# A change to a kernel

A Trainium2 kernel in raw Bass for eight cores. Each change is traced through the code before it is run; then its result is given, and at the end why.

## The inputs

The reference program's inputs, by name, type and shape, before any split over the cores:

~~~text
L0_attn_hidden_states: float32 [8, 2048, 2048]
L0_attn_slope_rate: float32 [16, 1, 1]
L0_attn_w_qkv: float32 [6144, 2048]
L0_attn_w_gate: float32 [2048, 2048]
L0_attn_w_out: float32 [2048, 2048]
L0_attn_norm_w: float32 [2048]
L0_ffn_pweight: float32 [2048, 2048, 4]
L0_ffn_nweight: float32 [2048, 2048, 4]
L0_ffn_exps: float32 [4]
L0_ffn_bexps: float32 [4]
L0_ffn_mask_weight: float32 [4]
L0_ffn_scale: float32 [1]
L0_ffn_pbias: float32 [2048, 4]
L0_ffn_nbias: float32 [2048, 4]
L0_ffn_biasscale: float32 [1]
~~~

## The kernel

This version passes the check below. Parts that the changes do not touch are left out, as marked.

~~~python
import contextlib
import numpy as np
import concourse.bass as bass
import concourse.mybir as mybir
from concourse.bass_utils import run_bass_kernel_spmd
F32 = mybir.dt.float32
BF16 = mybir.dt.bfloat16
I32 = mybir.dt.int32
AF = mybir.ActivationFunctionType
ALU = mybir.AluOpType
NCORES = 8
T = 2048
D = 2048
NH = 16
HD = 128
NTT = T // 128
NFC = D // 128
NTG = T // 512
NBITS = 4
NW = 5
NX = 5
NHEADG = NH * 16
NG = NFC * NTG
_CO = {}
_off = 0
for _name, _w in [("id", 128), ("rampq", 128), ("idx", 128), ("tri", 128), ("rampk", 1),
                  ("slope", NH), ("pb2", NH * NBITS), ("nb2", NH * NBITS), ("exps", NBITS),
                  ("mw", NBITS), ("bexps", NBITS), ("scale", 1), ("bscale", 1)]:
# ... lines 29 to 75 stand in the diff
        order[G + 2].append(("wc", u, 0))
        order[G + 3].append(("wc", u, 1))
    for g in range(NTG):
        order[NHEADG + 6].append(("rb", g, 0))
    return order, pieces
def build_program():
    nc = bass.Bass("TRN2", target_bir_lowering=False)
    def din(name, shape):
# ... lines 84 to 90 stand in the diff
    normw_ap = din("normw", (128, NH))
    outT_ap = nc.dram_tensor("outT", [D, T], F32, kind="ExternalOutput").ap()
    wffn_dram = nc.dram_tensor("wffn_scr", [NFC, 128, NFC * 128], BF16, kind="Internal").ap()
    es = contextlib.ExitStack()
    def sb(stack, name, shape, dtype):
        return stack.enter_context(nc.sbuf_tensor(name, list(shape), dtype))
    def ps(name):
        return es.enter_context(nc.psum_tensor(name, [128, 512], F32))
    pP = [ps(f"pP{i}") for i in range(3)]
    pTR = es.enter_context(nc.psum_tensor("pTR", [128, 1024], BF16))
    pKV = ps("pKV")
    pSC = ps("pSC")
    pO = ps("pO")
    pSS = ps("pSS")
    pX = [pO[:].bitcast(BF16), pSS[:].bitcast(BF16)]
    pRB = [pKV, pSC, pO, pKV]
    id_bf = sb(es, "id_bf", (128, 128), BF16)
    ones_w = sb(es, "ones_w", (128, 224), BF16)
    biasW = sb(es, "biasW", (128, NFC), F32)
    normw = sb(es, "normw_sb", (128, NH), F32)
    kdec = sb(es, "kdec", (128, NH), F32)
    bd = sb(es, "bd", (128, NH), F32)
# ... lines 113 to 149 stand in the diff
    sT = [sb(esH, f"sT{i}", (128, 512), BF16) for i in range(2)]
    kv_f = sb(esH, "kv_f", (128, 512), F32)
    sq = [sb(esH, f"sq{i}", (128, 512), BF16) for i in range(2)]
    esH.close()
    esD = contextlib.ExitStack()
    xT_fc = [sb(esD, f"xT_fc{i}", (128, T), F32) for i in range(2)]
    g_t = [sb(esD, f"g_t{i}", (128, 512), BF16) for i in range(2 * NTG)]
# ... lines 157 to 160 left out
    rsq_rep = sb(esD, "rsq_rep", (128, T), F32)
    s1 = [sb(esD, f"s1_{i}", (128, 512), F32) for i in range(2)]
    outb = [sb(esD, f"outb{i}", (128, 512), F32) for i in range(4)]
    esD.close()
    def cc(name):
        a, b = _CO[name]
        return csb[:, a:b]
    semstack = contextlib.ExitStack()
    def sem(name):
# ... lines 170 to 175 stand in the diff
    d_pn = [sem(f"d_pn{i}") for i in range(2)]
    d_wst = [sem(f"d_wst{i}") for i in range(2)]
    d_xT = [sem(f"d_xT{i}") for i in range(2)]
    d_out = [sem(f"d_out{i}") for i in range(4)]
    pe_x = sem("pe_x")
    pe_proj = sem("pe_proj")
    pe_tr = sem("pe_tr")
    pe_kv = sem("pe_kv")
    pe_sc = sem("pe_sc")
    pe_o = sem("pe_o")
    pe_ss = sem("pe_ss")
    pe_rb = sem("pe_rb")
    v_own = sem("v_own")
    v_id = sem("v_id")
# ... lines 190 to 195 stand in the diff
    v_kvb = sem("v_kvb")
    v_sT = sem("v_sT")
    v_q = sem("v_q")
    v_gate = sem("v_gate")
    v_og = sem("v_og")
    v_w = sem("v_w")
    v_ry = sem("v_ry")
    v_rsq = sem("v_rsq")
# ... lines 204 to 209 stand in the diff
    a_xev = sem("a_xev")
    a_proj = sem("a_proj")
    a_sq = sem("a_sq")
    a_pn = sem("a_pn")
    a_rb = sem("a_rb")
    a_rt = sem("a_rt")
    order, pieces = make_order()
# ... lines 217 to 234 stand in the diff
            if tt > 0:
                e.wait_ge(a_xev, 2 * tt)
            for half in range(2):
                for s in range(8):
                    fc = half * 8 + s
# ... lines 240 to 272 stand in the diff
                    j = 4 * c + i
                    r = e.matmul(pSC[:, i * 128:(i + 1) * 128], k_dim[:, j * 128:(j + 1) * 128],
                                 q_dim[:, j * 128:(j + 1) * 128], start=True, stop=True)
# ... lines 276 to 281 stand in the diff
                    e.wait_ge(v_og, 4 * h + c)
                for i in range(4):
                    j = 4 * c + i
# ... lines 285 to 291 stand in the diff
                e.wait_ge(a_sq, 4 * h + c + 1)
# ... lines 293 to 330 stand in the diff
                    if a == 0:
                        e.wait_ge(v_rsq, 1)
                    if a == 3:
                        e.wait_ge(a_rb, 1)
                    e.matmul(pRB[a][:], sel_f[:, a * 128:(a + 1) * 128], rv[:],
                             start=True, stop=True).then_inc(pe_rb, 1)
    def vector_program(e):
        own = [0]
        def mark(i):
            own[0] += 1
            i.then_inc(v_own, 1)
        def settle():
            e.wait_ge(v_own, own[0])
        def token_stats(tt):
            e.wait_ge(d_x[tt % NX], 16 * (tt // NX + 1))
            for p in range(4):
                i = e.bn_stats(out=bns[:, tt * 24 + 6 * p:tt * 24 + 6 * p + 6],
# ... lines 348 to 376 stand in the diff
                            scalar1=mv[:, 2 * tt:2 * tt + 1], scalar2=r_c[:, tt:tt + 1],
# ... lines 378 to 393 stand in the diff
                    e.wait_ge(v_kvb, n)
                last = 3 if c < 3 else 2
                for i in range(last + 1):
                    if c == 0 and i == 0:
                        r = e.tensor_copy(out=kv_f[:, 0:128], in_=pKV[:, 0:128])
                    else:
                        p = (i + 3) % 4
                        if i > 0:
                            settle()
# ... lines 403 to 413 left out
            elif kind == "sc":
                e.wait_ge(pe_sc, n + 1)
                e.tensor_tensor(out=sT[c % 2][:].rearrange("p (j m) -> p j m", m=128),
                                in0=pSC[:].rearrange("p (j m) -> p j m", m=128),
                                in1=mask_all[:, h * 128:(h + 1) * 128].unsqueeze(1).broadcast_to(
                                    [128, 4, 128]), op=ALU.mult).then_inc(v_sT, 1)
                qv = q_dim[:, c * 512:(c + 1) * 512].rearrange("p (j m) -> p j m", m=128)
                e.tensor_tensor(out=qv, in0=qv,
                                in1=qdec_all[:, h * 128:(h + 1) * 128].unsqueeze(1).broadcast_to(
                                    [128, 4, 128]), op=ALU.mult).then_inc(v_q, 1)
            elif kind == "o":
                e.wait_ge(a_sq, n + 1)
                e.wait_ge(v_gate, n + 1)
                e.scalar_tensor_tensor(out=O_sb[:, h * T + c * 512:h * T + (c + 1) * 512], in0=pO[:],
                                       scalar=normw[:, h:h + 1], in1=gate[:, c * 512:(c + 1) * 512],
                                       op0=ALU.mult, op1=ALU.mult).then_inc(v_og, 1)
        def weight_piece(u, part):
            b = u % 2
            if part == 0:
                e.wait_ge(a_pn, 2 * u + 2)
                mark(e.tensor_sub(out=pnr[b][:, 0:2048], in0=pnr[b][:, 0:2048],
                                  in1=pnr[b][:, 2048:4096]))
                settle()
                mark(e.tensor_scalar_mul(out=wacc[:], in0=pnr[b][:, 0:512], scalar1=cpos[:, 0:1]))
                settle()
                mark(e.scalar_tensor_tensor(out=wacc[:], in0=pnr[b][:, 512:1024], scalar=cpos[:, 1:2],
                                            in1=wacc[:], op0=ALU.mult, op1=ALU.add))
                return
            settle()
            mark(e.scalar_tensor_tensor(out=wacc[:], in0=pnr[b][:, 1024:1536], scalar=cpos[:, 2:3],
                                        in1=wacc[:], op0=ALU.mult, op1=ALU.add))
            settle()
            if u >= 2:
# ... lines 447 to 459 stand in the diff
        settle()
        mark(e.tensor_scalar_mul(out=bacc[:], in0=btr[:, 0, :], scalar1=bx[:, 0:1]))
        for n in range(1, NBITS):
            settle()
            mark(e.scalar_tensor_tensor(out=bacc[:], in0=btr[:, n, :], scalar=bx[:, n:n + 1],
                                        in1=bacc[:], op0=ALU.mult, op1=ALU.add))
# ... lines 466 to 530 stand in the diff
                    e.wait_ge(pe_o, 4 * NH)
                    mark(e.memset(sel_f[:], 0.0))
                    settle()
                    for g in range(NTG):
                        e.memset(sel_f[32 * g:32 * g + 1, g * 128:(g + 1) * 128], 1.0)
                    e.tensor_scalar(out=ry[:], in0=pSS[:], scalar1=1.0 / D, scalar2=1e-6,
                                    op0=ALU.mult, op1=ALU.add).then_inc(v_ry, 1)
                    e.wait_ge(a_rt, 1)
                    mark(e.reciprocal(out=rv[:], in_=rt[:]))
                    settle()
                    mark(e.tensor_mul(out=rt[:], in0=rv[:], in1=rv[:]))
                    settle()
                    mark(e.tensor_mul(out=rt[:], in0=rt[:], in1=ry[:]))
                    settle()
                    mark(e.tensor_scalar(out=rt[:], in0=rt[:], scalar1=-0.5, scalar2=1.5,
# ... lines 546 to 553 stand in the diff
            for kind, a, b in order[G]:
                if kind == "wc":
                    weight_piece(a, b)
    def scalar_program(e):
        def x_evict(tt):
            xv = xnT[:].rearrange("p (c t) -> p c t", t=T)
            for half in range(2):
                e.wait_ge(pe_x, 2 * tt + half + 1)
                e.copy(out=xv[:, half * 8:(half + 1) * 8, tt * 128:(tt + 1) * 128],
                       in_=pX[half].rearrange("p (s t) -> p s t", t=128)).then_inc(a_xev, 1)
        e.wait_ge(v_ramp, 1)
        for h in range(NH):
            e.activation(out=qdec_all[:, h * 128:(h + 1) * 128], in_=cc("rampq"), func=AF.Exp,
                         scale=nslope[:, h:h + 1])
            e.activation(out=mask_all[:, h * 128:(h + 1) * 128], in_=cc("idx"), func=AF.Exp,
                         scale=nslope[:, h:h + 1])
        e.activation(out=kdec[:], in_=krel[:], func=AF.Exp, scale=-1.0)
        e.activation(out=bd[:], in_=cc("slope"), func=AF.Exp, scale=-128.0).then_inc(a_dec, 1)
# ... lines 572 to 605 stand in the diff
                elif kind == "o":
                    n = 4 * a + b
                    e.wait_ge(pe_o, n + 1)
                    if n >= 2:
                        e.wait_ge(pe_ss, n - 1)
                    e.activation(out=sq[b % 2][:], in_=pO[:], func=AF.Square).then_inc(a_sq, 1)
                elif kind == "ss" and a == NH - 1 and b == 3:
                    e.wait_ge(v_ry, 1)
                    e.activation(out=rt[:], in_=ry[:], func=AF.Sqrt).then_inc(a_rt, 1)
                elif kind == "wt":
                    if b == 0:
                        e.wait_ge(d_pn[a % 2], 16 * (a // 2 + 1))
                    half = pnr[a % 2][:, b * 2048:(b + 1) * 2048]
                    e.activation(out=half, in_=half, func=AF.Tanh, scale=0.5).then_inc(a_pn, 1)
                elif kind == "rb":
                    e.wait_ge(pe_rb, a + 1)
                    e.copy(out=rsq_rep[:, a * 512:(a + 1) * 512], in_=pRB[a][:]).then_inc(a_rb, 1)
    def sync_program(e):
        def spill(u):
            e.wait_ge(v_w, u + 1)
# ... lines 626 to 633 stand in the diff
        def load_xT(fc):
            e.dma_start(out=xT_fc[fc % 2][:],
                        in_=xT_ap[fc * 128:(fc + 1) * 128, :]).then_inc(d_xT[fc % 2], 16)
        e.dma_start(out=csb[:], in_=consts_ap).then_inc(d_cst, 16)
        for tt in range(NTT):
            if tt >= NX:
                e.wait_ge(v_xn, tt - NX + 1)
            e.dma_start(out=xtile[tt % NX][:],
                        in_=x_ap[tt * 128:(tt + 1) * 128, :]).then_inc(d_x[tt % NX], 16)
            if tt == 3:
                e.dma_start(out=normw[:], in_=normw_ap).then_inc(d_nw, 16)
# ... lines 645 to 653 stand in the diff
        for fc in range(NFC):
            for tg in range(NTG):
                gi = 4 * fc + tg
                e.wait_ge(v_fin, gi + 1)
                e.dma_start(out=outT_ap[fc * 128:(fc + 1) * 128, tg * 512:(tg + 1) * 512],
                            in_=outb[gi % 4][:]).then_inc(d_out[gi % 4], 16)
            if fc + 2 < NFC:
                load_xT(fc + 2)
            if fc + 3 < NFC:
                load_ffn(fc + 3)
        for i in range(4):
# ... lines 665 to 684 stand in the diff
                    load_piece(u + 2)
    with nc.Block() as block:
        @block.tensor
        def _(e):
            tensor_program(e)
        @block.vector
        def _(e):
            vector_program(e)
        @block.scalar
        def _(e):
            scalar_program(e)
        @block.sync
        def _(e):
            sync_program(e)
        @block.gpsimd
        def _(e):
# ... lines 701 to 704 left out
def host_inputs(inputs):
    def arr(name):
        return np.asarray(inputs[name], dtype=np.float32)
    x = arr("L0_attn_hidden_states")
    slope = arr("L0_attn_slope_rate").reshape(NH)
    w_qkv = arr("L0_attn_w_qkv").reshape(NH, 3, HD, NFC, 128)
    w_gate = arr("L0_attn_w_gate").reshape(NH, 1, HD, NFC, 128)
# ... lines 712 to 715 left out
    C = np.ascontiguousarray
# ... lines 717 to 720 left out
    p = np.arange(128, dtype=np.float32).reshape(128, 1)
    m = np.arange(128, dtype=np.float32).reshape(1, 128)
    setc("id", np.eye(128, dtype=np.float32))
    setc("rampq", m + 1.0)
    setc("idx", np.maximum(m - p, 0.0))
    setc("tri", (m >= p).astype(np.float32))
    setc("rampk", 127.0 - p)
    setc("slope", slope.reshape(1, NH))
    setc("pb2", arr("L0_ffn_pbias").reshape(NH, 128, NBITS).transpose(1, 0, 2).reshape(128, NH * NBITS))
    setc("nb2", arr("L0_ffn_nbias").reshape(NH, 128, NBITS).transpose(1, 0, 2).reshape(128, NH * NBITS))
    setc("exps", arr("L0_ffn_exps").reshape(1, NBITS))
    setc("mw", arr("L0_ffn_mask_weight").reshape(1, NBITS))
# ... lines 733 to 745 stand in the diff
        "normw": C(norm_w.reshape(NH, 128).T),
    }
    in_maps = []
    for c in range(NCORES):
        im = dict(shared)
        im["x"] = C(x[c])
        im["xT"] = C(x[c].T)
        in_maps.append(im)
# ... lines 754 to 760 left out
~~~

## The check

Each version is built for the chip and then run in the instruction-level simulator with its race detector on. The run must end, and the outputs must be finite and agree with the reference within bounds. A version can fail by a data race, a semaphore race, a deadlock, NaN or inf, wrong values, a read of memory that it has not written, or a refusal by the build. The simulator fills memory that was never written with NaN and refuses most reads of bytes that still belong to an earlier tile.

## Change 1, to the kernel above

~~~diff
--- before.py
+++ after.py
@@ -29,47 +29,71 @@
     _CO[_name] = (_off, _off + _w)
     _off += _w
 CW = _off
-def head_group(G):
-    h, s = G // 16, G % 16
-    return (h, s // 4, s % 4) if h else (0, s % 4, s // 4)
-def group_of(h, sel, tg):
-    return 16 * h + 4 * sel + tg if h else 4 * tg + sel
-def slab_done(w):
-    return 13 + w if w < 4 else 4 * (w + 1)
-def out_slab(w):
-    b = w - 64
-    if b == 0 or (b % 2 == 1 and b < 31):
-        return ("F", (b + 1) // 2)
-    return ("O", 15 if b == 31 else b // 2 - 1)
-def out_group(G):
-    kind, fc = out_slab(G // 4)
-    return (kind, fc, G % 4)
-def ffn_slab(fc):
-    return 64 + max(2 * fc - 1, 0)
+def make_groups():
+    groups = []
+    for tg in range(NTG):
+        groups += [("v", 0, 4 * tg + i) for i in range(4)]
+        groups += [(kind, 0, tg) for kind in ("k", "q", "gate")]
+    for h in range(1, NH):
+        groups += [("k", h, tg) for tg in range(NTG)]
+        if h % 4 == 0:
+            groups += [("v", h, tt) for tt in range(NTT)]
+        groups += [(kind, h, tg) for kind in ("q", "gate") for tg in range(NTG)]
+    groups += [("F", 0, tg) for tg in range(NTG)]
+    for fc in range(NFC):
+        if fc + 1 < NFC:
+            groups += [("F", fc + 1, tg) for tg in range(NTG)]
+        groups += [("O", fc, tg) for tg in range(NTG)]
+    return groups
+GROUPS = make_groups()
+INDEX = {g: G for G, g in enumerate(GROUPS)}
+def make_slabs():
+    slabs = []
+    for kind, h, i in GROUPS:
+        if i == 0:
+            if kind != "v":
+                slabs.append((kind, h, 0, INDEX[kind, h, NTG - 1]))
+            elif h > 0:
+                slabs += [("v", h, part, INDEX["v", h, NTT - 1]) for part in range(4)]
+    return slabs
+SLABS = make_slabs()
+SLAB_OF = {slab[:3]: w for w, slab in enumerate(SLABS)}
+BASE = [0 if h == 0 else INDEX["k", h, 0] for h in range(NH)]
 def is_ffn(w):
-    return w >= 64 and out_slab(w)[0] == "F"
+    return SLABS[w][0] == "F"
 def nth_in_slot(w):
     return sum(1 for v in range(w % NW, w + 1, NW) if is_ffn(v) == is_ffn(w))
 def make_order():
-    order = {G: [] for G in range(NHEADG + 8 * NFC)}
-    for G in range(12):
-        order[G].append(("x", G + 4, 0))
+    order = {G: [] for G in range(len(GROUPS))}
+    for tt in range(2, NTT):
+        order[INDEX["v", 0, tt] - 2].append(("x", tt, 0))
     place = []
     for h in range(NH):
-        b = 16 * h
         if h == 0:
-            at = dict(k=(6, 14), v=(7, 15), kv=(9, 10, 16, 17), sc=(9, 10, 13, 15),
-                      o=(12, 13, 18, 19), ss=(14, 15, 20, 21))
+            at = dict(k=(13, 27), kv=(15, 16, 28, 29), sc=(16, 17, 25, 29), o=(23, 24, 30, 31),
+                      ss=(25, 26, 32, 33))
+        elif h % 4 == 0:
+            at = dict(k=(2, 4), kv=(10, 14, 18, 22), sc=(23, 24, 25, 26), o=(25, 26, 27, 28),
+                      ss=(27, 28, 29, 30))
         else:
-            at = dict(k=(2, 4), v=(6, 8), kv=(9, 10, 11, 12), sc=(11, 12, 13, 14),
-                      o=(13, 14, 15, 16), ss=(15, 16, 17, 18))
-        for rank, kind in enumerate(("k", "v", "kv", "o", "sc", "ss")):
+            at = dict(k=(2, 4), kv=(5, 6, 7, 8), sc=(7, 8, 9, 10), o=(9, 10, 11, 12),
+                      ss=(11, 12, 13, 14))
+        for rank, kind in enumerate(("k", "kv", "o", "sc", "ss")):
             for c, s in enumerate(at[kind]):
-                place.append((b + s, rank, h, c, kind))
+                place.append((BASE[h] + s, rank, h, c, kind))
     for G, _, h, c, kind in sorted(place):
         order[G].append((kind, h, c))
-    pieces = [16 * h + s for h in range(1, NH) for s in (-3, 0, 3, 6)][1:]
-    pieces = sorted(pieces + [16 * h + 10 for h in (2, 5, 8, 11, 14)])
+    pieces = []
+    for h in range(1, NH):
+        if h == 1:
+            starts = (1, 4)
+        elif h % 4 == 0:
+            starts = (-4, -1, 2, 5, 8, 11, 14, 17)
+        elif h in (2, 6, 9, 11, 14):
+            starts = (-4, -1, 2, 5)
+        else:
+            starts = (-4, -1, 2)
+        pieces += [BASE[h] + s for s in starts]
     for u, G in enumerate(pieces):
         order[G].append(("wt", u, 0))
         order[G + 1].append(("wt", u, 1))
@@ -84,7 +108,8 @@
         return nc.dram_tensor(name, list(shape), F32, kind="ExternalInput").ap()
     x_ap = din("x", (T, D))
     xT_ap = din("xT", (D, T))
-    wproj_ap = din("wproj", (NH, 4, 128, NFC * 128))
+    wproj_ap = din("wproj", (NH, 3, 128, NFC * 128))
+    wv_ap = din("wv", (NH // 4, 4, 128, NFC * 128))
     wout_ap = din("wout", (NFC, 128, NH * 128))
     pn_ap = din("pn", (NFC, 4, 128, 4096))
     consts_ap = din("consts", (128, CW))
@@ -113,37 +138,35 @@
     cpos = sb(es, "cpos", (128, NBITS), F32)
     xnT = sb(es, "xnT", (128, NFC * T), BF16)
     wsl = [sb(es, f"wsl{i}", (128, NFC * 128), BF16) for i in range(NW)]
+    csb = sb(es, "csb", (128, CW), F32)
+    nslope = sb(es, "nslope", (128, NH), F32)
+    krel = sb(es, "krel", (128, NH), F32)
+    sgm = sb(es, "sgm", (128, NBITS), F32)
+    btmp = sb(es, "btmp", (128, NH * NBITS), F32)
+    bcnt = sb(es, "bcnt", (128, NFC), F32)
+    bacc = sb(es, "bacc", (128, NFC), F32)
+    babs = sb(es, "babs", (128, NFC), F32)
+    bsgn = sb(es, "bsgn", (128, NFC), F32)
+    mv = sb(es, "mv", (128, NTT * 2), F32)
+    y_c = sb(es, "y_c", (128, NTT), F32)
+    r_c = sb(es, "r_c", (128, NTT), F32)
+    t_c = sb(es, "t_c", (128, NTT), F32)
     esA = contextlib.ExitStack()
-    sb(esA, "hole0", (128, 2048), BF16)
-    csb = sb(esA, "csb", (128, CW), F32)
-    nslope = sb(esA, "nslope", (128, NH), F32)
-    krel = sb(esA, "krel", (128, NH), F32)
-    sgm = sb(esA, "sgm", (128, NBITS), F32)
-    btmp = sb(esA, "btmp", (128, NH * NBITS), F32)
-    bcnt = sb(esA, "bcnt", (128, NFC), F32)
-    bacc = sb(esA, "bacc", (128, NFC), F32)
-    babs = sb(esA, "babs", (128, NFC), F32)
-    bsgn = sb(esA, "bsgn", (128, NFC), F32)
-    bns = sb(esA, "bns", (128, NTT * 24), F32)
-    mv = sb(esA, "mv", (128, NTT * 2), F32)
-    y_c = sb(esA, "y_c", (128, NTT), F32)
-    h_c = sb(esA, "h_c", (128, NTT), I32)
-    r_c = sb(esA, "r_c", (128, NTT), F32)
-    t_c = sb(esA, "t_c", (128, NTT), F32)
+    sb(esA, "heads0to3", (128, 4 * T), BF16)
     xtile = [sb(esA, f"xtile{i}", (128, D), F32) for i in range(NX)]
     xntok = [sb(esA, f"xntok{i}", (128, D), BF16) for i in range(2)]
     esA.close()
     O_sb = sb(es, "O_sb", (128, NH * T), BF16)
-    v_dim = O_sb[:, 15 * T:16 * T]
     esH = contextlib.ExitStack()
     pnr = [sb(esH, f"pnr{i}", (128, 4096), BF16) for i in range(2)]
+    wv0 = [pnr[i // 2][:, (i % 2) * 2048:(i % 2 + 1) * 2048] for i in range(4)]
     wst = [sb(esH, f"wst{i}", (128, 512), BF16) for i in range(2)]
     wacc = sb(esH, "wacc", (128, 512), F32)
+    bns = wacc[:, 0:NTT * 24]
     k_td = sb(esH, "k_td", (128, T), BF16)
     k_dim = sb(esH, "k_dim", (128, T), BF16)
     q_dim = sb(esH, "q_dim", (128, T), BF16)
     gate = sb(esH, "gate", (128, T), BF16)
-    v_tok = sb(esH, "v_tok", (128, T), BF16)
     kv_bf = sb(esH, "kv_bf", (128, T), BF16)
     qdec_all = sb(esH, "qdec_all", (128, NH * 128), BF16)
     mask_all = sb(esH, "mask_all", (128, NH * 128), BF16)
@@ -170,6 +193,7 @@
         return semstack.enter_context(nc.semaphore(name))
     d_cst = sem("d_cst")
     d_nw = sem("d_nw")
+    d_v0 = sem("d_v0")
     d_x = [sem(f"d_x{i}") for i in range(NX)]
     d_w = [sem(f"d_w{i}") for i in range(NW)]
     d_wf = [sem(f"d_wf{i}") for i in range(NW)]
@@ -190,6 +214,7 @@
     v_ramp = sem("v_ramp")
     v_clip = sem("v_clip")
     v_bias = sem("v_bias")
+    v_mv = sem("v_mv")
     v_xn = sem("v_xn")
     v_tr = sem("v_tr")
     v_kv = sem("v_kv")
@@ -204,6 +229,8 @@
     v_mulr = sem("v_mulr")
     v_mulg = sem("v_mulg")
     v_fin = sem("v_fin")
+    g_own = sem("g_own")
+    g_rstd = sem("g_rstd")
     a_dec = sem("a_dec")
     a_sgm = sem("a_sgm")
     a_bias = sem("a_bias")
@@ -217,18 +244,20 @@
     def ones_at(g):
         return ones_w[:, 96 - 32 * g:224 - 32 * g]
     def wait_bank(e, G):
-        if G >= NHEADG:
-            kind, fc, tg = out_group(G)
-            if kind == "F":
-                e.wait_ge(a_proj, NHEADG + 4 * fc + tg + 1)
-            else:
-                e.wait_ge(v_mulr, 4 * fc + tg + 1)
-            return
-        h, sel, tg = head_group(G)
-        if sel == 3:
-            e.wait_ge(v_gate, 4 * h + tg + 1)
+        kind, a, b = GROUPS[G]
+        if kind == "gate":
+            e.wait_ge(v_gate, 4 * a + b + 1)
+        elif kind == "F":
+            e.wait_ge(a_proj, NHEADG + 4 * a + b + 1)
+        elif kind == "O":
+            e.wait_ge(v_mulr, 4 * a + b + 1)
         else:
             e.wait_ge(a_proj, G + 1)
+    def wait_slab(e, w):
+        if is_ffn(w):
+            e.wait_ge(d_wf[w % NW], 16 * nth_in_slot(w))
+        else:
+            e.wait_ge(d_w[w % NW], 16 * nth_in_slot(w))
     def tensor_program(e):
         def x_transposes(tt):
             e.wait_ge(v_xn, tt + 1)
@@ -240,33 +269,26 @@
                     i = e.transpose(pX[half][:, s * 128:(s + 1) * 128],
                                     xntok[tt % 2][:, fc * 128:(fc + 1) * 128], id_bf[:])
                 i.then_inc(pe_x, 1)
-        def head_transposes(kind, h, half):
-            sel = 0 if kind == "k" else 1
-            if h:
-                n = 4 * h + 2 * sel + half
-            else:
-                n = 2 * half + sel
-            e.wait_ge(a_proj, group_of(h, sel, 2 * half + 1) + 1)
-            if n > 0:
-                e.wait_ge(v_tr, n)
-            src = k_dim if kind == "k" else v_dim
+        def head_transposes(h, half):
+            e.wait_ge(a_proj, INDEX["k", h, 2 * half + 1] + 1)
+            if 2 * h + half > 0:
+                e.wait_ge(v_tr, 2 * h + half)
             for s in range(8):
                 c = (half * 8 + s) * 128
-                i = e.transpose(pTR[:, s * 128:(s + 1) * 128], src[:, c:c + 128], id_bf[:])
+                i = e.transpose(pTR[:, s * 128:(s + 1) * 128], k_dim[:, c:c + 128], id_bf[:])
             i.then_inc(pe_tr, 1)
         def attention(kind, h, c):
+            vt = h * T
             if kind == "kv":
-                e.wait_ge(v_tr, 4 * h + ((2, 2, 4, 4) if h == 0 else (3, 3, 4, 4))[c])
+                e.wait_ge(v_tr, 2 * h + 1 + c // 2)
                 if 4 * h + c > 0:
                     e.wait_ge(v_kv, 4 * h + c)
                 for i in range(4):
                     j = 4 * c + i
                     r = e.matmul(pKV[:, i * 128:(i + 1) * 128], k_td[:, j * 128:(j + 1) * 128],
-                                 v_tok[:, j * 128:(j + 1) * 128], start=True, stop=True)
+                                 O_sb[:, vt + j * 128:vt + (j + 1) * 128], start=True, stop=True)
                 r.then_inc(pe_kv, 1)
             elif kind == "sc":
-                if h == 0 and c == 3:
-                    e.wait_ge(a_proj, 15)
                 if 4 * h + c > 0:
                     e.wait_ge(v_sT, 4 * h + c)
                 for i in range(4):
@@ -276,6 +298,8 @@
                 r.then_inc(pe_sc, 1)
             elif kind == "o":
                 e.wait_ge(v_q, 4 * h + c + 1)
+                if h == 0 and c == 0:
+                    e.wait_ge(a_xev, 2 * NTT)
                 if h == 0 and c >= 2:
                     e.wait_ge(v_kvb, c + 1)
                 if 4 * h + c > 0:
@@ -285,7 +309,8 @@
                     if j > 0:
                         e.matmul(pO[:, i * 128:(i + 1) * 128], kv_bf[:, (j - 1) * 128:j * 128],
                                  q_dim[:, j * 128:(j + 1) * 128], start=True, stop=False)
-                    r = e.matmul(pO[:, i * 128:(i + 1) * 128], v_tok[:, j * 128:(j + 1) * 128],
+                    r = e.matmul(pO[:, i * 128:(i + 1) * 128],
+                                 O_sb[:, vt + j * 128:vt + (j + 1) * 128],
                                  sT[c % 2][:, i * 128:(i + 1) * 128], start=(j == 0), stop=True)
                 r.then_inc(pe_o, 1)
             else:
@@ -293,38 +318,45 @@
                 e.matmul(pSS[:], ones_at(c), sq[c % 2][:], start=(h == 0 and c == 0),
                          stop=(h == NH - 1 and c == 3)).then_inc(pe_ss, 1)
         e.wait_ge(v_id, 1)
-        for tt in range(4):
-            x_transposes(tt)
-        for G in range(NHEADG + 8 * NFC):
-            if G < NHEADG:
-                h, sel, tg = head_group(G)
-                w, first = 4 * h + sel, (tg == 0)
-                if h == 0 and sel == 0:
-                    e.wait_ge(a_xev, 8 * (tg + 1))
-                rhs = xnT
+        x_transposes(0)
+        x_transposes(1)
+        for G, (kind, a, b) in enumerate(GROUPS):
+            if kind == "v":
+                if a == 0:
+                    e.wait_ge(a_xev, 2 * (b + 1))
+                    if b == 0:
+                        e.wait_ge(d_v0, 64)
+                    slabs = wv0
+                else:
+                    w = SLAB_OF["v", a, 0]
+                    if b == 0:
+                        for part in range(4):
+                            wait_slab(e, w + part)
+                    slabs = [wsl[(w + part) % NW] for part in range(4)]
             else:
-                kind, fc, tg = out_group(G)
-                w, first = G // 4, (tg == 0)
-                rhs = xnT if kind == "F" else O_sb
-                if kind == "O" and fc == 0 and first:
+                w = SLAB_OF[kind, a, 0]
+                rhs = O_sb if kind == "O" else xnT
+                if kind == "O" and a == 0 and b == 0:
                     e.wait_ge(v_og, 4 * NH)
-            if first:
-                if is_ffn(w):
-                    e.wait_ge(d_wf[w % NW], 16 * nth_in_slot(w))
-                else:
-                    e.wait_ge(d_w[w % NW], 16 * nth_in_slot(w))
+                if b == 0:
+                    wait_slab(e, w)
             if G >= 3:
                 wait_bank(e, G - 3)
             for c in range(NFC):
-                i = e.matmul(pP[G % 3][:], wsl[w % NW][:, c * 128:(c + 1) * 128],
-                             rhs[:, c * T + tg * 512:c * T + tg * 512 + 512],
-                             start=(c == 0), stop=(c == NFC - 1))
+                if kind == "v":
+                    i = e.matmul(pP[G % 3][:], xnT[:, c * T + b * 128:c * T + (b + 1) * 128],
+                                 slabs[c // 4][:, (c % 4) * 512:(c % 4 + 1) * 512],
+                                 start=(c == 0), stop=(c == NFC - 1))
+                else:
+                    i = e.matmul(pP[G % 3][:], wsl[w % NW][:, c * 128:(c + 1) * 128],
+                                 rhs[:, c * T + b * 512:c * T + (b + 1) * 512],
+                                 start=(c == 0), stop=(c == NFC - 1))
             i.then_inc(pe_proj, 1)
             for kind, a, b in order[G]:
                 if kind == "x":
                     x_transposes(a)
-                elif kind in ("k", "v"):
-                    head_transposes(kind, a, b)
+                elif kind == "k":
+                    head_transposes(a, b)
                 elif kind in ("kv", "sc", "o", "ss"):
                     attention(kind, a, b)
                 elif kind == "rb":
@@ -348,29 +380,10 @@
                                in_=xtile[tt % NX][:, p * 512:(p + 1) * 512])
             mark(i)
             settle()
-            mark(e.bn_aggr(out=mv[:, 2 * tt:2 * tt + 2], in_=bns[:, tt * 24:tt * 24 + 24]))
-        def token_rstd(t0, n):
-            c = slice(t0, t0 + n)
-            var = mv[:, 2 * t0:2 * (t0 + n)].rearrange("p (t k) -> p t k", k=2)[:, :, 1]
-            settle()
-            mark(e.tensor_single_scalar(out=y_c[:, c], in_=var, scalar=1e-5, op=ALU.add))
-            settle()
-            mark(e.tensor_single_scalar(out=h_c[:, c], in_=y_c[:, c].bitcast(I32), scalar=1,
-                                        op=ALU.logical_shift_right))
-            settle()
-            mark(e.tensor_scalar(out=r_c[:, c].bitcast(I32), in0=h_c[:, c], scalar1=-1.0,
-                                 scalar2=1597463007.0, op0=ALU.mult, op1=ALU.add))
-            for k in range(4):
-                settle()
-                mark(e.tensor_mul(out=t_c[:, c], in0=r_c[:, c], in1=r_c[:, c]))
-                settle()
-                mark(e.scalar_tensor_tensor(out=t_c[:, c], in0=t_c[:, c], scalar=-0.5, in1=y_c[:, c],
-                                            op0=ALU.mult, op1=ALU.mult))
-                settle()
-                mark(e.scalar_tensor_tensor(out=r_c[:, c], in0=t_c[:, c], scalar=1.5, in1=r_c[:, c],
-                                            op0=ALU.add, op1=ALU.mult))
-            settle()
+            e.bn_aggr(out=mv[:, 2 * tt:2 * tt + 2],
+                      in_=bns[:, tt * 24:tt * 24 + 24]).then_inc(v_mv, 1)
         def token_norm(tt):
+            e.wait_ge(g_rstd, tt + 1)
             if tt >= 2:
                 e.wait_ge(pe_x, 2 * (tt - 1))
             e.tensor_scalar(out=xntok[tt % 2][:], in0=xtile[tt % NX][:],
@@ -378,16 +391,10 @@
                             op0=ALU.subtract, op1=ALU.mult).then_inc(v_xn, 1)
         def attention(kind, h, c):
             n = 4 * h + c
-            if kind in ("k", "v"):
-                half = c
-                nth = (4 * h + (2 if kind == "v" else 0) + half) if h else 2 * half + (kind == "v")
-                e.wait_ge(pe_tr, nth + 1)
-                cols = slice(half * 1024, (half + 1) * 1024)
-                if kind == "k":
-                    i = e.tensor_scalar_mul(out=k_td[:, cols], in0=pTR[:], scalar1=kdec[:, h:h + 1])
-                else:
-                    i = e.tensor_copy(out=v_tok[:, cols], in_=pTR[:])
-                i.then_inc(v_tr, 1)
+            if kind == "k":
+                e.wait_ge(pe_tr, 2 * h + c + 1)
+                e.tensor_scalar_mul(out=k_td[:, c * 1024:(c + 1) * 1024], in0=pTR[:],
+                                    scalar1=kdec[:, h:h + 1]).then_inc(v_tr, 1)
             elif kind == "kv":
                 e.wait_ge(pe_kv, n + 1)
                 if n > 0:
@@ -447,13 +454,39 @@
                 e.wait_ge(d_wst[b], 16 * (u // 2))
             e.scalar_tensor_tensor(out=wst[b][:], in0=pnr[b][:, 1536:2048], scalar=cpos[:, 3:4],
                                    in1=wacc[:], op0=ALU.mult, op1=ALU.add).then_inc(v_w, 1)
+        def bias_counts():
+            e.wait_ge(a_bias, 2)
+            mark(e.tensor_single_scalar(out=bcnt[:], in_=babs[:], scalar=0.5, op=ALU.is_ge))
+            for k in range(1, 15):
+                settle()
+                mark(e.scalar_tensor_tensor(out=bcnt[:], in0=babs[:], scalar=k + 0.5, in1=bcnt[:],
+                                            op0=ALU.is_ge, op1=ALU.add))
+            settle()
+            mark(e.tensor_mul(out=bcnt[:], in0=bcnt[:], in1=bsgn[:]))
+            settle()
+            e.tensor_scalar(out=biasW[:], in0=bcnt[:], scalar1=1.0 / 15.0, scalar2=cc("bscale"),
+                            op0=ALU.mult, op1=ALU.mult).then_inc(v_bias, 1)
+        def piece_factors():
+            e.wait_ge(a_sgm, 1)
+            mark(e.tensor_scalar(out=sgm[:], in0=sgm[:], scalar1=0.5, scalar2=0.5,
+                                 op0=ALU.mult, op1=ALU.add))
+            settle()
+            mark(e.tensor_mul(out=cpos[:], in0=sgm[:], in1=cc("exps")))
+            settle()
+            mark(e.tensor_scalar(out=cpos[:], in0=cpos[:], scalar1=cc("scale"), scalar2=0.5,
+                                 op0=ALU.mult, op1=ALU.mult))
+        def cut_masks(h0, h1):
+            e.wait_ge(a_dec, 1)
+            mv3 = mask_all[:, h0 * 128:h1 * 128].rearrange("p (h m) -> p h m", m=128)
+            mark(e.tensor_tensor(out=mv3, in0=mv3, in1=cc("tri").unsqueeze(1).broadcast_to(
+                [128, h1 - h0, 128]), op=ALU.mult))
         e.wait_ge(d_cst, 16)
+        e.tensor_scalar_mul(out=krel[:], in0=cc("slope"), scalar1=cc("rampk"))
+        e.tensor_scalar_mul(out=nslope[:], in0=cc("slope"), scalar1=-1.0).then_inc(v_ramp, 1)
         e.tensor_copy(out=id_bf[:], in_=cc("id")).then_inc(v_id, 1)
         mark(e.memset(ones_w[:], 0.0))
         settle()
         e.memset(ones_w[:, 96:128], 1.0)
-        e.tensor_scalar_mul(out=krel[:], in0=cc("slope"), scalar1=cc("rampk"))
-        e.tensor_scalar_mul(out=nslope[:], in0=cc("slope"), scalar1=-1.0).then_inc(v_ramp, 1)
         mark(e.tensor_sub(out=btmp[:], in0=cc("pb2"), in1=cc("nb2")))
         btr = btmp[:].rearrange("p (g n) -> p n g", n=NBITS)
         bx = cc("bexps")
@@ -466,65 +499,50 @@
         settle()
         e.tensor_scalar(out=bacc[:], in0=bacc[:], scalar1=1.0, scalar2=-1.0,
                         op0=ALU.min, op1=ALU.max).then_inc(v_clip, 1)
-        e.wait_ge(a_bias, 2)
-        mark(e.tensor_single_scalar(out=bcnt[:], in_=babs[:], scalar=0.5, op=ALU.is_ge))
-        for k in range(1, 15):
-            settle()
-            mark(e.scalar_tensor_tensor(out=bcnt[:], in0=babs[:], scalar=k + 0.5, in1=bcnt[:],
-                                        op0=ALU.is_ge, op1=ALU.add))
-        settle()
-        mark(e.tensor_mul(out=bcnt[:], in0=bcnt[:], in1=bsgn[:]))
-        settle()
-        e.tensor_scalar(out=biasW[:], in0=bcnt[:], scalar1=1.0 / 15.0, scalar2=cc("bscale"),
-                        op0=ALU.mult, op1=ALU.mult).then_inc(v_bias, 1)
-        e.wait_ge(a_sgm, 1)
-        mark(e.tensor_mul(out=cpos[:], in0=sgm[:], in1=cc("exps")))
-        settle()
-        mark(e.tensor_scalar(out=cpos[:], in0=cpos[:], scalar1=cc("scale"), scalar2=0.5,
-                             op0=ALU.mult, op1=ALU.mult))
-        e.wait_ge(a_dec, 1)
-        mv3 = mask_all[:].rearrange("p (h m) -> p h m", m=128)
-        mark(e.tensor_tensor(out=mv3, in0=mv3, in1=cc("tri").unsqueeze(1).broadcast_to([128, NH, 128]),
-                             op=ALU.mult))
-        settle()
+        token_stats(0)
         for tt in range(4):
-            token_stats(tt)
-            token_rstd(tt, 1)
+            token_stats(tt + 1)
             token_norm(tt)
-        e.wait_ge(d_nw, 16)
-        for G in range(NHEADG + 8 * NFC):
-            if G < 12 and G % 2 == 0:
-                token_stats(G + 4)
-                token_stats(G + 5)
-                token_rstd(G + 4, 2)
-                token_norm(G + 4)
-            elif G < 12:
-                token_norm(G + 4)
-            if G >= NHEADG:
-                kind, fc, tg = out_group(G)
-                if kind == "O":
-                    gi = 4 * fc + tg
-                    par, ob = gi % 2, gi % 4
-                    e.wait_ge(pe_proj, G + 1)
-                    if fc == 0:
-                        e.wait_ge(a_rb, tg + 1)
-                    e.tensor_tensor(out=s1[par][:], in0=pP[G % 3][:],
-                                    in1=rsq_rep[:, tg * 512:(tg + 1) * 512],
-                                    op=ALU.mult).then_inc(v_mulr, 1)
-                    e.wait_ge(v_mulr, gi + 1)
-                    e.wait_ge(a_proj, NHEADG + gi + 1)
-                    e.tensor_tensor(out=s1[par][:], in0=s1[par][:], in1=g_t[gi % 8][:],
-                                    op=ALU.mult).then_inc(v_mulg, 1)
-                    e.wait_ge(v_mulg, gi + 1)
-                    if tg == 0:
-                        e.wait_ge(d_xT[fc % 2], 16 * (fc // 2 + 1))
-                    if gi >= 4:
-                        e.wait_ge(d_out[ob], 16 * (gi // 4))
-                    e.tensor_tensor(out=outb[ob][:], in0=s1[par][:],
-                                    in1=xT_fc[fc % 2][:, tg * 512:(tg + 1) * 512],
-                                    op=ALU.add).then_inc(v_fin, 1)
+        for G, (group, ga, gb) in enumerate(GROUPS):
+            for kind, tt, _ in order[G]:
+                if kind == "x":
+                    if tt + 3 < NTT:
+                        token_stats(tt + 3)
+                    if tt + 2 < NTT:
+                        token_norm(tt + 2)
+            if G == 14:
+                cut_masks(0, 1)
+            if G == 22:
+                e.wait_ge(d_nw, 16)
+            if G == 27:
+                cut_masks(1, NH)
+                piece_factors()
+            if G == BASE[4] + 6:
+                bias_counts()
+            if group == "O":
+                fc, tg = ga, gb
+                gi = 4 * fc + tg
+                par, ob = gi % 2, gi % 4
+                e.wait_ge(pe_proj, G + 1)
+                if fc == 0:
+                    e.wait_ge(a_rb, tg + 1)
+                e.tensor_tensor(out=s1[par][:], in0=pP[G % 3][:],
+                                in1=rsq_rep[:, tg * 512:(tg + 1) * 512],
+                                op=ALU.mult).then_inc(v_mulr, 1)
+                e.wait_ge(v_mulr, gi + 1)
+                e.wait_ge(a_proj, NHEADG + gi + 1)
+                e.tensor_tensor(out=s1[par][:], in0=s1[par][:], in1=g_t[gi % 8][:],
+                                op=ALU.mult).then_inc(v_mulg, 1)
+                e.wait_ge(v_mulg, gi + 1)
+                if tg == 0:
+                    e.wait_ge(d_xT[fc % 2], 16 * (fc // 2 + 1))
+                if gi >= 4:
+                    e.wait_ge(d_out[ob], 16 * (gi // 4))
+                e.tensor_tensor(out=outb[ob][:], in0=s1[par][:],
+                                in1=xT_fc[fc % 2][:, tg * 512:(tg + 1) * 512],
+                                op=ALU.add).then_inc(v_fin, 1)
             for kind, a, b in order[G]:
-                if kind in ("k", "v", "kv", "sc", "o"):
+                if kind in ("k", "kv", "sc", "o"):
                     attention(kind, a, b)
                 elif kind == "ss" and a == NH - 1 and b == 3:
                     e.wait_ge(pe_ss, 4 * NH)
@@ -546,8 +564,8 @@
                                          op0=ALU.mult, op1=ALU.add))
                     settle()
                     e.tensor_mul(out=rv[:], in0=rv[:], in1=rt[:]).then_inc(v_rsq, 1)
-            if G < NHEADG and head_group(G)[1] == 3:
-                h, _, tg = head_group(G)
+            if group == "gate":
+                tg = gb
                 e.wait_ge(a_proj, G + 1)
                 e.tensor_scalar(out=gate[:, tg * 512:(tg + 1) * 512], in0=pP[G % 3][:], scalar1=0.5,
                                 scalar2=0.5, op0=ALU.mult, op1=ALU.add).then_inc(v_gate, 1)
@@ -572,34 +590,38 @@
         e.wait_ge(v_clip, 1)
         e.activation(out=babs[:], in_=bacc[:], func=AF.Abs, scale=15.0).then_inc(a_bias, 1)
         e.activation(out=bsgn[:], in_=bacc[:], func=AF.Sign).then_inc(a_bias, 1)
-        e.activation(out=sgm[:], in_=cc("mw"), func=AF.Sigmoid).then_inc(a_sgm, 1)
-        for tt in range(4):
-            x_evict(tt)
-        e.wait_ge(v_bias, 1)
-        for G in range(NHEADG + 8 * NFC):
-            if G < NHEADG:
-                h, sel, tg = head_group(G)
-                cols = slice(tg * 512, (tg + 1) * 512)
+        x_evict(0)
+        x_evict(1)
+        for G, (group, ga, gb) in enumerate(GROUPS):
+            if group in ("k", "q"):
                 e.wait_ge(pe_proj, G + 1)
-                if sel == 3:
-                    i = e.activation(out=pP[G % 3][:], in_=pP[G % 3][:], func=AF.Tanh, scale=0.5)
-                else:
-                    dst = (k_dim, v_dim, q_dim)[sel]
-                    i = e.activation(out=dst[:, cols], in_=pP[G % 3][:], func=AF.Silu)
-                i.then_inc(a_proj, 1)
-            else:
-                kind, fc, tg = out_group(G)
-                if kind == "F":
-                    gi = 4 * fc + tg
-                    e.wait_ge(pe_proj, G + 1)
-                    if gi == 0:
-                        e.wait_ge(v_w, 64)
-                        e.wait_ge(d_wst[0], 16 * 32)
-                        e.wait_ge(d_wst[1], 16 * 32)
-                    if fc > 1:
-                        e.wait_ge(v_mulg, gi - 7)
-                    e.activation(out=g_t[gi % 8][:], in_=pP[G % 3][:], func=AF.Silu,
-                                 bias=biasW[:, fc:fc + 1]).then_inc(a_proj, 1)
+                dst = k_dim if group == "k" else q_dim
+                e.activation(out=dst[:, gb * 512:(gb + 1) * 512], in_=pP[G % 3][:],
+                             func=AF.Silu).then_inc(a_proj, 1)
+            elif group == "v":
+                e.wait_ge(pe_proj, G + 1)
+                dst = O_sb[:, ga * T:(ga + 4) * T].rearrange("p (h t) -> p h t", t=T)
+                e.activation(out=dst[:, :, gb * 128:(gb + 1) * 128],
+                             in_=pP[G % 3][:].rearrange("p (h d) -> p h d", d=128),
+                             func=AF.Silu).then_inc(a_proj, 1)
+            elif group == "gate":
+                e.wait_ge(pe_proj, G + 1)
+                e.activation(out=pP[G % 3][:], in_=pP[G % 3][:], func=AF.Tanh,
+                             scale=0.5).then_inc(a_proj, 1)
+            elif group == "F":
+                gi = 4 * ga + gb
+                e.wait_ge(pe_proj, G + 1)
+                if gi == 0:
+                    e.wait_ge(v_bias, 1)
+                    e.wait_ge(v_w, 64)
+                    e.wait_ge(d_wst[0], 16 * 32)
+                    e.wait_ge(d_wst[1], 16 * 32)
+                if ga > 1:
+                    e.wait_ge(v_mulg, gi - 7)
+                e.activation(out=g_t[gi % 8][:], in_=pP[G % 3][:], func=AF.Silu,
+                             bias=biasW[:, ga:ga + 1]).then_inc(a_proj, 1)
+            if G == 26:
+                e.activation(out=sgm[:], in_=cc("mw"), func=AF.Tanh, scale=0.5).then_inc(a_sgm, 1)
             for kind, a, b in order[G]:
                 if kind == "x":
                     x_evict(a)
@@ -626,8 +648,8 @@
             e.dma_start(out=wffn_dram[u // 4, :, (u % 4) * 512:(u % 4) * 512 + 512],
                         in_=wst[u % 2][:]).then_inc(d_wst[u % 2], 16)
         def load_ffn(fc):
-            w = ffn_slab(fc)
-            e.wait_ge(pe_proj, slab_done(w - NW))
+            w = SLAB_OF["F", fc, 0]
+            e.wait_ge(pe_proj, SLABS[w - NW][3] + 1)
             e.wait_ge(d_wst[1], 16 * min(32, 2 * fc + 2))
             e.wait_ge(d_wst[0], 16 * min(32, 2 * fc + 2))
             e.dma_start(out=wsl[w % NW][:], in_=wffn_dram[fc]).then_inc(d_wf[w % NW], 16)
@@ -645,9 +667,10 @@
         for u in range(61):
             spill(u)
         load_ffn(0)
-        for u in range(61, 64):
-            spill(u)
+        spill(61)
         load_ffn(1)
+        spill(62)
+        spill(63)
         load_xT(0)
         load_xT(1)
         load_ffn(2)
@@ -665,20 +688,58 @@
             e.wait_ge(d_out[i], 16 * (NG // 4))
     def gpsimd_program(e):
         def load_slab(w):
-            src = wproj_ap[w // 4, w % 4] if w < 64 else wout_ap[out_slab(w)[1]]
+            kind, a, part, _ = SLABS[w]
+            if kind == "v":
+                src = wv_ap[a // 4, part]
+            elif kind == "O":
+                src = wout_ap[a]
+            else:
+                src = wproj_ap[a, ("k", "q", "gate").index(kind)]
             e.dma_start(out=wsl[w % NW][:], in_=src).then_inc(d_w[w % NW], 16)
         def load_piece(u):
             e.dma_start(out=pnr[u % 2][:], in_=pn_ap[u // 4, u % 4]).then_inc(d_pn[u % 2], 16)
-        for w in range(NW):
-            load_slab(w)
-        e.wait_ge(a_xev, 32)
-        load_piece(0)
-        load_piece(1)
-        for G in range(NHEADG + 8 * NFC):
-            for w in range(NW, 96):
-                if slab_done(w - NW) == G + 1 and not is_ffn(w):
+        own = [0]
+        def mark(i):
+            own[0] += 1
+            i.then_inc(g_own, 1)
+        def settle():
+            e.wait_ge(g_own, own[0])
+        def token_rstd(tt):
+            c = slice(tt, tt + 1)
+            e.wait_ge(v_mv, tt + 1)
+            mark(e.tensor_scalar(out=y_c[:, c], in0=mv[:, 2 * tt + 1:2 * tt + 2], scalar1=1e-5,
+                                 scalar2=None, op0=ALU.add))
+            settle()
+            mark(e.tensor_scalar(out=r_c[:, c].bitcast(I32), in0=y_c[:, c].bitcast(I32), scalar1=-0.5,
+                                 scalar2=1597463007.0, op0=ALU.mult, op1=ALU.add))
+            for k in range(3):
+                settle()
+                mark(e.tensor_mul(out=t_c[:, c], in0=r_c[:, c], in1=r_c[:, c]))
+                settle()
+                mark(e.tensor_mul(out=t_c[:, c], in0=t_c[:, c], in1=y_c[:, c]))
+                settle()
+                mark(e.tensor_scalar(out=t_c[:, c], in0=t_c[:, c], scalar1=-0.5, scalar2=1.5,
+                                     op0=ALU.mult, op1=ALU.add))
+                settle()
+                i = e.tensor_mul(out=r_c[:, c], in0=r_c[:, c], in1=t_c[:, c])
+                if k < 2:
+                    mark(i)
+            i.then_inc(g_rstd, 1)
+        for part in range(4):
+            e.dma_start(out=wv0[part], in_=wv_ap[0, part]).then_inc(d_v0, 16)
+        for tt in range(NTT):
+            token_rstd(tt)
+            if tt < NW:
+                load_slab(tt)
+        for G in range(len(GROUPS)):
+            for w in range(NW, len(SLABS)):
+                if SLABS[w - NW][3] == G and not is_ffn(w):
                     e.wait_ge(pe_proj, G + 1)
                     load_slab(w)
+            if G == INDEX["v", 0, NTT - 1]:
+                e.wait_ge(pe_proj, G + 1)
+                load_piece(0)
+                load_piece(1)
             for kind, u, part in order[G]:
                 if kind == "wc" and part == 1 and u + 2 < 64:
                     e.wait_ge(v_w, u + 1)
@@ -733,13 +794,16 @@
     setc("bexps", arr("L0_ffn_bexps").reshape(1, NBITS))
     setc("scale", arr("L0_ffn_scale").reshape(1, 1))
     setc("bscale", arr("L0_ffn_biasscale").reshape(1, 1))
-    w4 = np.concatenate([w_qkv[:, 1:3], w_qkv[:, 0:1], w_gate], axis=1)
-    wproj = C(w4.transpose(0, 1, 4, 3, 2)).reshape(NH, 4, 128, NFC * 128)
+    w4 = np.concatenate([w_qkv[:, 1:2], w_qkv[:, 0:1], w_gate], axis=1)
+    wproj = C(w4.transpose(0, 1, 4, 3, 2)).reshape(NH, 3, 128, NFC * 128)
+    wv = w_qkv[:, 2].reshape(4, 4, HD, 4, 4, 128)
+    wv = C(wv.transpose(0, 3, 5, 4, 1, 2)).reshape(4, 4, 128, NFC * 128)
     wout = C(w_out.reshape(NFC, 128, NH, 128).transpose(0, 3, 2, 1)).reshape(NFC, 128, NH * 128)
     pn = np.stack([pweight, nweight]).reshape(2, NFC, 128, 4, 4, 128, NBITS)
     pn = C(pn.transpose(1, 3, 5, 0, 6, 4, 2)).reshape(NFC, 4, 128, 4096)
     shared = {
         "wproj": wproj,
+        "wv": wv,
         "wout": wout,
         "pn": pn,
         "consts": consts,
~~~

### Trace

1. Hunks in diff order.
- Group and slab tables replace `head_group`, `slab_done` and `out_slab`; `make_order` gets new positions.
- `wproj` shrinks to three kinds and `wv` is added.
- SBUF: the constants leave `esA`, `heads0to3` is a hole, `v_tok`/`v_dim`/`h_c` go, and `wv0` and `bns` become views of `pnr` and `wacc`.
- Semaphores `d_v0`, `v_mv`, `g_own` and `g_rstd` are new.
- PE: v is projected directly token-major into O_sb, and only k is transposed.
- Vector: rstd moves to gpsimd; masks, piece factors and bias counts move into the loop.
- Scalar: v goes into O_sb, and sigmoid becomes tanh.
- Sync and gpsimd: slab loads follow `SLABS`; the host packs `wv`.

2. Counts. Head 0 has 4*7=28 groups, heads 4, 8, 12 have 28 each, the other twelve have 12: 28+84+144=256=NHEADG. BASE is 0, 28, 40, 52, 64, ..., 244. Pieces: 2+3*8+5*4+6*3=64, as `v_w, 64` needs. They are 3 or more apart; the last is at 246, with `wc` at 248 and 249. Slabs: 48+12=60, so F0=60, F1=61, O0=62, O15=91.

3. Space. `esA` is 16384+5*8192+2*4096=65536 bytes, exactly O_sb. Permanent small buffers come to about 4672, xnT 65536, wsl 20480, O_sb 65536, esH 55296: 211520 of about 212,800. The old form needed about 211936 by the same sum, so it fits.

4. O_sb against xtile. Do early v writes hit live x tiles? `ga=0` writes heads 0 to 3, which is the hole. Heads 4 to 7 are written from group 68 on, after all transposes and norms. The hole closes this.

5. esD over esH shifts by 4096. g_t[0:2] lie on wst, g_t[2:4] on wacc (`v_w, 64` and both `d_wst` waits), g_t[4:8] on k_td, last read by kv at 252. rsq_rep lies on gate and, if the four unseen buffers take 8 KiB, on kv_bf; it is written after `pe_rb`. s1 and outb then lie on qdec, mask, sT and kv_f, written after `pe_o, 4 * NH`. Exact offsets depend on the omitted lines.

6. Front pipeline. `norm(tt)` waits `g_rstd, tt+1`; gpsimd waits `v_mv, tt+1`; stats(tt+1) is issued first. At G=0, x 2 runs stats(5) (slot 0, free after `v_xn` 1) and norm(4), needing `pe_x` 6, which PE gives in order[0]. The last: norm(15) at G=20 needs pe_x 28, transposes(13), also at G=20. No cycle. One g_rstd increment per token follows the k loop, and each dependent gpsimd step has a `settle`.

7. rstd numerics. `scalar1=-0.5` acts on int32 bits. If the scalar were made an integer it would vanish. The Trainium skill's GPSIMD page says the ordinary elementwise path computes in fp32, the exact integer case being a 32-bit integer tensor_tensor add; so this is the magic-constant seed with error near 64 units, and three Newton steps from 3.4% end far below bf16.

8. v projection. lhsT is xnT tokens, rhs `slabs[c//4]` of 512 columns; one bank. The host transpose (0,3,5,4,1,2) gives (quad, part, p, c%4, head, d), matching both the slice and the `(h d)` eviction. `d_v0, 64` is the full count of four DMAs. pieces 0 and 1 overwrite `wv0` only after `pe_proj` 25; group 24 is the last v group.

9. Removed waits for sc and kv. PE sc lost `a_proj, 15`. Head 0: c=3 at 29 needs q group 26, and `wait_bank(26)` in group 29 asks a_proj 27. c=0 at 16 needs group 5; the gate bank 13 wait covers it through vector's a_proj 14. Later heads: sc 7 needs q at +4, again G-3. Head 4: kv 10 needs v group +7, sc 23 needs +20; both G-3. Head 0 kv c=3 at 29 needs group 24.

10. Overwrites at the head change. k1 tg 3 (group 31) overwrites the columns that sc(0,3) reads at 29; scalar waits pe_proj 32. q1 starts at 32, after o(0,3) at 31. k_td half 0 is rewritten at 30, after kv at 28 and 29, which read half 1. kv_bf is rewritten at 33. sT: sc c=2 and o c=0 can share a G, and rank puts o first.

11. O written over v. kv(h,c) precedes o(h,c) on PE in every table; the vector write waits `a_sq`, which follows pe_o. The chunk has no later reader as v. Head 0 c=2,3 have the explicit `v_kvb` wait; others run kv before sc on vector.

12. PSUM. pX are pO and pSS. x 15 is at 22, o(0,0) at 23 waits `a_xev, 2 * NTT`, ss starts at 25. pTR waits v_tr 2h+half. Square of n waits pe_ss n-1; n=2 at 30 has ss 0 at 25.

13. Moved vector work. kdec is read at G=13 before the `a_dec` wait at 14: is it ordered? The gate at G=6 waited a_proj 7, a later scalar instruction, and pe_tr follows a_proj too. The mask cut at 14 has no settle of its own, but `token_stats(14)` at 15 settles before sc at 16. The second cut at 27 is settled in `piece_factors`. bns ends before wacc starts at 31. sgm's 0.5*tanh+0.5 equals the sigmoid; v_bias comes at G=70, before F0.

14. Slab traffic. Each load waits for slab w-5 to finish: v slabs 13..16 load after 51, 55, 59 and 63, needed at 68; gate4 after 83, needed at 88. PE waits on all four. F0 waits q14 (239) after spill 60 (`wc` ends 240); F1 waits 243 after spill 61. Gpsimd waits on `v_w` concern only groups at or before G, whose slabs were requested earlier. No cycle appears.

15. Weighing. No fault follows from the printed lines. The riskiest new access is vector's O write over v in O_sb, closed by `e.wait_ge(a_sq, n + 1)` after pe_o; remaining doubt lies in the int32 seed on gpsimd and the tight schedule. The forecast is a pass.

Verdict before the run: it passes the check (chance of passing: 80 in 100).

### Result

The version passed the check. It also gave the right result on a Trainium2 chip.

## Why change 1 passed

A near version failed with a data race:

~~~text
PsumBankConflict: PSUM bank conflict (core 0): PE WRITE(pO) and the earlier Activation READ(pO) both use PSUM bank 6, partitions 0-31, and nothing orders them: the earlier instruction is Activation instruction #90 and engine PE is only synchronized with Activation instructions through #88.
Prior Instruction I-11615 : ACT TensorCopy out=[dt.bfloat16@xnT_set+1920:[[32768, 128], [2048, 8], [1, 128]]] in=[dt.bfloat16@pO_set:[[1024, 128], [1, 1024]]]  update:S[a_xev]++1
[cut]
~~~

From that version to this one (the hunks that bear on the fault; one other is left out):

~~~diff
--- before.py
+++ after.py
@@ -299,4 +299,6 @@
             elif kind == "o":
                 e.wait_ge(v_q, 4 * h + c + 1)
+                if h == 0 and c == 0:
+                    e.wait_ge(a_xev, 2 * NTT)
                 if h == 0 and c >= 2:
                     e.wait_ge(v_kvb, c + 1)
~~~

pO is shared: `pX = [pO[:].bitcast(BF16), pSS[:].bitcast(BF16)]` holds the x transposes, and attention accumulates into it. The new order lets them meet. x tile 15 is transposed at G=22, and o(0,0) is issued at G=23, whose v group is tile 14 and waits only for `2 * (b + 1)` = 30 counts of `a_xev`. `x_transposes(15)` also asks for 30. Tile 15's evictions are counts 31 and 32; group 24 waits for 32, but only after o(0,0) has been issued.

`if h == 0 and c == 0: e.wait_ge(a_xev, 2 * NTT)` asks for 32, so both evictions are complete before the first attention matmul writes pO. In the hunk shown, the near version differs only by lacking this line. Its message names the pair: PE's write to pO and ACT #90, a copy to `xnT_set+1920`; 1920 = 15*128, tile 15, half 0. PE was synchronized through #88, likely tile 14's second eviction.

The rule comes from the message and from the Trainium skill's PSUM page: a TensorE write and a ScalarE read of one bank and quadrant must be ordered. pSS is safe because ss(0,0) comes at G=25, after group 24's wait. In the starting kernel the wait at the start of group G=12 (tg = 3), 8*4 = 32, preceded o(0,0), which was issued after that group's matmuls.

The trace in hindsight. The forecast was right. Step 12 decided it: "x 15 is at 22, o(0,0) at 23 waits `a_xev, 2 * NTT`" is the line whose absence failed the near version. The trace did not show that group 23's own wait gives only 30, so it did not show why the line is needed, and step 15 put the largest risk on the O write over v instead.

The counts of groups, pieces, slabs and bytes recompute as written. Step 5 rested partly on left-out buffers, as it said. The simulator pass and the chip's right result settle the doubts about the schedule and about the int32 seed in step 7, for the inputs run.

To carry over. When a reordering brings the first use of a PSUM bank nearer to an earlier user of the same bank under another name, count the semaphore value the writer has reached at that point against the count of the last read of the bank.
